# A change to a kernel

A Trainium2 kernel in raw Bass. Each change is traced through the code before it is run; then its result is given, and at the end why.

## The inputs

From the reference program:

~~~python
kernel_name = 'mk_gnn_resnorm_d4_gnn_r16_e42ae9'
~~~

The reference program's inputs, by name, type and shape:

~~~text
x: float32 [6250, 128]
src: int32 [100000]
dst: int32 [100000]
edge_attr_4: float32 [100000, 4]
edge_attr_8: float32 [100000, 8]
node_vec1: float32 [6250, 1]
L0_gnn_w_lin1_s: float32 [32, 32]
L0_gnn_w_lin1_v: float32 [32, 32]
L0_gnn_fc_w1: float32 [8, 64]
L0_gnn_fc_w2: float32 [64, 128]
L0_gnn_w_lin2_s: float32 [64, 32]
L0_gnn_w_lin2_v: float32 [64, 32]
L1_gnn_W0: float32 [128, 256]
L1_gnn_b0: float32 [256]
L1_gnn_W1: float32 [256, 256]
L1_gnn_b1: float32 [256]
L1_gnn_W2: float32 [256, 256]
L1_gnn_b2: float32 [256]
L1_gnn_W3: float32 [256, 128]
L1_gnn_b3: float32 [128]
L1_gnn_a0: float32 [1]
L1_gnn_a1: float32 [1]
L1_gnn_a2: float32 [1]
L1_gnn_g0: float32 [256]
L1_gnn_beta0: float32 [256]
L1_gnn_g1: float32 [256]
L1_gnn_beta1: float32 [256]
L1_gnn_g2: float32 [256]
L1_gnn_beta2: float32 [256]
L2_gnn_W_self: float32 [128, 128]
L2_gnn_b_self: float32 [128]
L2_gnn_W_neigh: float32 [128, 128]
L2_gnn_b_neigh: float32 [128]
L3_gnn_W_src: float32 [128, 128]
L3_gnn_W_dst: float32 [128, 128]
L3_gnn_att_src: float32 [2, 64]
L3_gnn_att_dst: float32 [2, 64]
L3_gnn_bias: float32 [128]
L3_gnn_prelu_w: float32 [128]
~~~

## The kernel

This version passes the check below. Parts that the changes do not touch are left out, as marked.

~~~python
import numpy as np
import concourse.bass as bass
from concourse import mybir
from contextlib import ExitStack
F32 = mybir.dt.float32
I32 = mybir.dt.int32
F16 = mybir.dt.float16
U32 = mybir.dt.uint32
ALU = mybir.AluOpType
ACT = mybir.ActivationFunctionType
AX = mybir.AxisListType
P = 128
N = 6250
E = 100000
D = 128
HID = 256
MUL = 32
NT = -(-N // P)
NB = NT + 1
LASTN = N - (NT - 1) * P
TC = -(-E // P)
TAIL = E - (TC - 1) * P
PADKEY = NT * P
G8 = 8
NG = 104
RING = 4
NCH = NG * G8
# ... lines 28 to 30 left out
PW = 136
EV, SRC, LO = 128, 131, 132
AW = 260
# ... lines 34 to 44 left out
        self.sem, self.n = sem, 0
class Steps:
    def __init__(self, eng, count):
        self.eng, self.c, self.turn, self.per, self.k = eng, count, None, 0, 0
    def loop(self, turn, per):
        self.turn, self.per, self.k = turn, per, 0
    def end(self, turns):
        assert self.k == self.per, (self.k, self.per)
        self.c.n += turns * self.per
        self.turn = None
# ... lines 55 to 61 left out
    def reached(self):
        return self.c.n if self.turn is None else self.turn * self.per + (self.c.n + self.k)
    def wait(self, but=0):
        self.eng.wait_ge(self.c.sem, self.reached() - but)
class Chip:
    def __init__(self, nc, ctx):
        self.nc, self.ctx = nc, ctx
        sb = self.sb
        self.ps = ctx.enter_context(nc.psum_tensor("ps", [P, 8, 512], F32))
        self.ident = sb("ident", [P, P])
        self.ones = sb("ones", [P, P])
        self.upper = sb("upper", [P, P])
        self.iota = sb("iota", [P, P])
        self.iota_b = sb("iota_b", [P, NB])
        self.eps = sb("eps", [P, 1])
        self.own = sb("own", [P, 1])
        self.x = sb("x", [P, NB, D])
        self.acc = sb("acc", [P, NB, AW])
# ... lines 80 to 82 left out
        self.idx = {k: sb(f"index_{k}", [P, NCH], I32) for k in ("dst", "src")}
        self.lo = {k: sb(f"place_{k}", [P, NCH]) for k in ("dst", "src")}
        self.bin_of = {k: sb(f"bin_of_{k}", [1, NCH], I32) for k in ("dst", "src")}
        self.rows = sb("rows", [P, 2, G8, GW])
        self.hot = sb("hot", [P, 2, G8, P])
        self.pay = sb("pay", [P, 2, G8, PW])
        self.iota_c = self.hot[0:64, 0, :, :].rearrange("p j n -> p (j n)")[:, 0:NCH]
        sem = self.sem
# ... lines 91 to 95 left out
        self.load = sem("load_done")
# ... lines 97 to 104 left out
    def sb(self, name, shape, dt=F32):
        return self.ctx.enter_context(self.nc.sbuf_tensor(name, shape, dt))
    def sem(self, name):
        return Count(self.ctx.enter_context(self.nc.semaphore(name)))
    def hold(self, eng, count, value):
        eng.wait_ge(count.sem, value)
        eng.sem_inc(self.held.sem, 1)
def tiles(ap, n, width):
    return ap.rearrange("(n p) f -> p n f", p=P)
def setup(c, A, s):
    nc = c.nc
    with nc.Block() as block:
        @block.gpsimd
        def _(pool):
# ... lines 119 to 123 left out
            pool.affine_select(out=c.ident[:, :], in_=c.ident[:, :], compare_op=ALU.not_equal, fill=1.0,
                               base=0, pattern=[[-1, P]], channel_multiplier=1)
            pool.affine_select(out=c.upper[:, :], in_=c.upper[:, :], compare_op=ALU.is_ge, fill=1.0,
                               base=0, pattern=[[-1, P]], channel_multiplier=1)
# ... lines 128 to 152 left out
        def _(sp):
            sp.wait_ge(c.dve.sem, 2)
            for k in ("dst", "src"):
                sp.dma_start(s.key[k][:, 0:TC - 1], A[k + "_main"]).then_inc(s.keys_loaded.sem, 16)
                sp.dma_start(s.key[k][0:TAIL, TC - 1:TC], A[k + "_tail"]).then_inc(s.keys_loaded.sem, 16)
            sp.wait_ge(s.keys_loaded.sem, 64)
    c.ready.n = 1
# ... lines 160 to 182 stand in the diff
    st(dve.tensor_copy(s.nch[:, :], s.cj[:, :])).wait()
    st(dve.tensor_tensor_scan(s.inc[:, :], c.ones[:, 0:NB], s.nch[:, :], 0.0, ALU.mult, ALU.add)).wait()
    st(dve.tensor_tensor(s.exc[:, :], s.inc[:, :], s.nch[:, :], ALU.subtract)).wait()
# ... lines 186 to 222 stand in the diff
    pe.matmul(c.ps[:, banks[1], 0:NB], c.upper[:, :], s.cnt[:, :], start=True, stop=True).then_inc(s.summed.sem, 1)
    pe.wait_ge(s.ended.sem, s.ended.n + 1)
    pe.transpose(c.ps[0:NB, banks[2], 0:P], s.inc[:, :], c.ident[:, :]).then_inc(s.turned.sem, 1)
    pe.wait_ge(s.passed.sem, s.passed.n + 1)
    half = NCH // 2
    for i, bank in enumerate((banks[3], banks[0])):
        last = pe.matmul(c.ps[0:1, bank, 0:half], c.ones[0:NT, 0:1], s.past[0:NT, i * half:(i + 1) * half],
# ... lines 230 to 244 stand in the diff
            sort_dve(c, s, dve, "dst", (4, 5, 6, 7))
# ... lines 246 to 271 stand in the diff
        body(0, h)
    with eng.Fori(1, turns - (ahead > 0)) as i:
        for h in range(per):
            body(i, h)
    if ahead:
# ... lines 277 to 282 left out
def after(i, h, by=1, per=2):
# ... lines 284 to 292 left out
def scatter_dst(c, A, s):
# ... lines 294 to 300 left out
    with nc.Block() as block:
        @block.sync
        def _(sp):
            def load(i, h, n):
                q = 2 * i + h
                width = G8 * P if n == G8 else E - SCG * G8 * P
                if not first(i):
                    sp.wait_ge(m.h_mm.sem, q * 2 - 2 + m.h_mm.n)
                sp.dma_start(s.ea8[:, h, 0:width], A["ea8"][:, at(q, G8 * P, 0, width)]).then_inc(m.ea[h].sem, 16)
            all_groups(sp, load)
# ... lines 311 to 337 left out
        def _(dve):
            sort_dve(c, s, dve, "src", (4, 5, 6, 7))
            st = Steps(dve, c.dve)
            st(dve.tensor_copy(s.run[:, :], s.key["dst"][:, :])).wait()
            st(dve.scalar_tensor_tensor(s.run[:, :], s.run[:, :], float(PADKEY), s.run[:, :], ALU.is_lt, ALU.mult)).wait()
            st(dve.scalar_tensor_tensor(s.vsrc, s.run[:, :], 256.0, s.lof["src"], ALU.mult, ALU.add)).wait()
            st(dve.tensor_scalar(s.vsrc, s.vsrc, 1.0, None, ALU.add))
        @block.scalar
        def _(act):
            def payload(i, h, n):
# ... lines 348 to 357 left out
                for b in range(2):
# ... lines 359 to 363 left out
                    for j in range(k):
                        last = nc.scalar.activation(to[:, j, :, 0, :], w4[:, j, :, 0, :], ACT.Copy,
                                                    scale=s.attr[:, at(q, G8, 4 * b + j, 1), 0])
                    last.then_inc(m.copied.sem, 1)
            act.wait_ge(s.prefilled.sem, s.prefilled.n)
# ... lines 369 to 371 left out
        def _(pool):
            pool.wait_ge(s.prefilled.sem, s.prefilled.n)
            for q in range(SCG + 1):
                c.hold(pool, m.copied, m.copied.n + 2 * q + 2)
                for j in range(G8 if q < SCG else REST):
                    t = q * G8 + j
                    pool.indirect_dma_start(s.dst_rows, bass.IndirectOffsetOnAxis(ap=s.pos_i[:, t:t + 1], axis=0),
                                            c.pay[:, q % 2, j, :], None).then_inc(m.sc[q % 2].sem, 16)
# ... lines 380 to 392 left out
        def _(dve):
            st = Steps(dve, c.dve)
            st(dve.tensor_copy(s.kept_place, s.pos["src"]))
            st(dve.tensor_copy(s.kept_value, s.vsrc))
def split_src(c, s, dve):
    st = Steps(dve, c.dve)
    st(dve.memset(s.columns[:, :, TC:NCH], 0.0))
    for i, kept in enumerate((s.kept_place, s.kept_value)):
        st(dve.tensor_copy(s.col_i, kept)).wait()
        st(dve.tensor_scalar(s.col_h, s.col_i, 10, None, ALU.arith_shift_right)).wait()
        st(dve.tensor_scalar(s.col_i, s.col_i, 1023, None, ALU.bitwise_and)).wait()
        st(dve.tensor_copy(s.columns[:, 2 * i, 0:TC], s.col_h))
        st(dve.tensor_copy(s.columns[:, 2 * i + 1, 0:TC], s.col_i)).wait()
def join_src(c, s, dve):
    v, st = c.nc.vector, Steps(dve, c.dve)
    st(v.tensor_copy(s.sum_i, s.sums[:, 1, :])).wait()
    st(v.tensor_scalar(s.sum_h, s.sum_i, 8, None, ALU.arith_shift_right))
    st(v.tensor_scalar(s.sum_i, s.sum_i, 255, None, ALU.bitwise_and)).wait()
    st(v.tensor_copy(s.sums[:, 1, :], s.sum_h))
    st(v.tensor_scalar(c.lo["src"][:, :], s.sum_i, -1.0, None, ALU.add)).wait()
    st(v.scalar_tensor_tensor(c.idx["src"][:, :], s.sums[:, 0, :], 4.0, s.sums[:, 1, :], ALU.mult, ALU.add))
def load_bins(c, eng, k, q):
    _, vals = c.nc.values_load_multi_w_load_instructions(
        c.bin_of[k][0:1, at(q, G8, 0, G8)], engines=[eng], min_val=0, max_val=NB - 1,
        skip_runtime_bounds_check_because="the sort makes them from 0 to NB - 1")
    return vals
PLACES = 3
def lay_places(c, act, bank=PLACES):
    act.activation(c.ps[:, bank, 0:P], c.iota[:, :], ACT.Copy).then_inc(c.places_laid.sem, 1)
def wait_places(c, dve):
    dve.wait_ge(c.places_laid.sem, c.places_laid.n + 1)
def one_hot(c, h, places):
    c.nc.vector.tensor_tensor(c.hot[:, h, :, :], c.ps[:, PLACES, 0:P].unsqueeze(1).broadcast_to([P, G8, P]),
                              places.broadcast_to([P, G8, P]), ALU.is_equal).then_inc(c.hot_ready.sem, 1)
# ... lines 427 to 430 left out
    to = c.acc[:, bass.ds(bin_, 1), 0:width]
    c.nc.vector.tensor_tensor(to, to, product, ALU.add).then_inc(c.added.sem, 1)
def end_pass(c, per):
    c.mm.n += NCH
    c.added.n += NCH
    c.hot_ready.n += NG
    c.places_laid.n += 1
    for g in c.gathered[0:per]:
        g.n += 16 * NCH // per
# ... lines 440 to 446 stand in the diff
    scaled_in = lambda b, t, j: c.ps[:, 4 + 2 * b:6 + 2 * b, (j % 4) * 3 * MUL:(j % 4 + 1) * 3 * MUL] if t is None else \
        c.ps[:, 4 + 2 * b + t, 0:4 * 3 * MUL].rearrange("p (j a u) -> p j a u", j=4, a=3)
    plain_in = lambda b: c.ps[:, 4 + 2 * b:6 + 2 * b, 4 * 3 * MUL:4 * 4 * MUL].rearrange("p t (j u) -> p t j u", j=4)
    with nc.Block() as block:
        @block.sync
        def _(sp):
            def load(i, r):
# ... lines 454 to 457 left out
                sp.dma_start(s.pay4[:, r, :, :], rows3[:, at(q, G8, 0, G8), :]).then_inc(m.pay[r].sem, 16)
            written_out(NG, load, RING)
        @block.scalar
        def _(act):
            def indices(i, r):
                q = RING * i + r
                act.wait_ge(m.pay[r].sem, i * 16 + (m.pay[r].n + 16))
                nc.scalar.activation(c.idx["dst"][:, at(q, G8, 0, G8)], s.pay4[:, r, :, SRC],
                                     ACT.Copy).then_inc(c.idx_ready.sem, 1)
                nc.scalar.activation(c.lo["dst"][:, at(q, G8, 0, G8)], s.pay4[:, r, :, LO],
                                     ACT.Copy).then_inc(m.kept.sem, 1)
            def scaled(i, r):
# ... lines 470 to 472 left out
                act.wait_ge(m.pay[r].sem, i * 16 + (m.pay[r].n + 16))
                for j in range(G8):
# ... lines 475 to 481 left out
                    for a in range(3):
                        to = scaled_in(j // 4, None, j)[:, :, a * MUL:(a + 1) * MUL]
                        last = nc.scalar.activation(to, w13, ACT.Copy,
                                                    scale=s.pay4[:, r, j, EV + a:EV + a + 1])
# ... lines 486 to 492 left out
        def _(pool):
            def ready(q):
                c.hold(pool, c.idx_ready, c.idx_ready.n + q + 1)
                if q >= RING:
                    c.hold(pool, m.prod, m.prod.n + 2 * (q - RING + 1))
            gather(c, pool, "dst", table, lambda q, j: rows_of(q % RING)[:, j, :], ready)
        @block.vector
        def _(dve):
            def hot(i, r):
                q = RING * i + r
                dve.wait_ge(m.pay[r].sem, i * 16 + (m.pay[r].n + 16))
# ... lines 504 to 506 left out
            def products(i, r, b, step):
# ... lines 508 to 529 left out
                else:
                    dve.wait_ge(m.dotted.sem, q * 2 + (m.dotted.n + b + 1))
                    nc.vector.tensor_reduce(s.prod4[:, js, 0, 0:MUL], s.dot.rearrange("p j a u -> p j u a"),
                                            AX.X, ALU.add).then_inc(m.prod.sem, 1)
# ... lines 534 to 574 left out
def gather(c, pool, k, table, to, ready, size=G8, per=RING):
# ... lines 576 to 592 left out
def aggregate(c, s, k, table, width, used, columns=(0, 0), before=None, bins=None):
    nc = c.nc
    n0, per = columns
    half, half_group = NCH // 2, G8 // 2
# ... lines 597 to 599 left out
    bank = lambda q, j: (q * G8 + j) % ahead
    last_ = n0 + per * NG == NCH
    with nc.Block() as block:
        @block.scalar
        def _(act):
            def value(q, r, j):
# ... lines 606 to 609 left out
                for i in range(2):
                    last = nc.scalar.activation(s.row_val[:, z, i, :], s.row_hot[:, z, :], ACT.Copy,
                                                scale=s.columns[:, 2 + i, at(q, per, n0 + j, 1)])
# ... lines 613 to 633 left out
        def _(pool):
            def ready(q):
                if q >= 2 * RING:
                    c.hold(pool, c.mm, c.mm.n + (q - 2 * RING + 1) * half_group)
            to = lambda q, j: row_of(c, s, q // 2 % RING, (q % 2) * half_group + j, used)[:, 0:width]
            gather(c, pool, k, table, to, ready, half_group, 2 * RING)
        @block.vector
        def _(dve):
# ... lines 642 to 656 left out
            def own(k):
# ... lines 658 to 685 left out
        def _(pe):
# ... lines 687 to 693 left out
            def turn(k):
                if k >= 2:
                    pe.wait_ge(m.back.sem, m.back.n + k - 1)
                pe.transpose(c.ps[:, 4 + k % 2, 0:P], c.x[:, k, :], c.ident[:, :]).then_inc(m.turned.sem, 1)
            def multiply(k):
                pe.wait_ge(m.back.sem, m.back.n + k + 1)
                if k >= 2:
                    pe.wait_ge(m.taken.sem, m.taken.n + k - 1)
                pe.matmul(c.ps[:, 6 + k % 2, 0:D], s.ut4[:, k % 4, 0:P], s.wself[:, :], start=True,
                          stop=True).then_inc(m.multiplied.sem, 1)
# ... lines 704 to 724 left out
        def _(sp):
            if bins is not None:
                sp.dma_start(bins, c.bin_of["dst"][:, :]).then_inc(m.sent.sem, 16)
                sp.wait_ge(m.sent.sem, m.sent.n + 16)
                sp.dma_start(s.bin_i[:, :], bins[0, :].partition_broadcast(P)).then_inc(m.sent.sem, 16)
                sp.wait_ge(m.sent.sem, m.sent.n + 32)
# ... lines 731 to 739 left out
def node_product(c, s, feed, parts, part_width, products, steps, take):
# ... lines 741 to 748 left out
    with nc.Block() as block:
# ... lines 750 to 770 left out
        def _(pe):
            def turn(k, slot, free):
# ... lines 773 to 808 left out
def one(k):
    return slice(k, k + 1) if isinstance(k, int) else bass.ds(k, 1)
# ... lines 811 to 814 left out
    v, st = c.nc.vector, Steps(dve, c.dve)
# ... lines 816 to 830 left out
def root(c, s, to, src, bias, width=None):
# ... lines 832 to 835 left out
        def _(act):
            if width:
                act.wait_ge(m.moments.sem, m.moments.n + 1)
            nc.scalar.activation(to, src, ACT.Sqrt, bias=bias).then_inc(m.rooted.sem, 1)
        @block.vector
        def _(dve):
            if width:
                moments(c, s, dve, width)
                dve.wait_ge(c.dve.sem, c.dve.n)
                dve.sem_inc(m.moments.sem, 1)
            dve.wait_ge(m.rooted.sem, m.rooted.n + 1)
            Steps(dve, c.dve)(nc.vector.reciprocal(to, to))
    m.rooted.n += 1
    m.moments.n += bool(width)
def normalise(c, s, self_term=False, clear=False, table=None, out=None):
    nc = c.nc
    root(c, s, c.rstd[:, :], c.mv[:, :, 1], c.eps[:, 0:1], D)
    with nc.Block() as block:
# ... lines 854 to 867 left out
        def _(sp):
            for g in range(NSEG):
                sp.wait_ge(s.m.part.sem, s.m.part.n + g + 1)
                src = seg(c.acc, g)[:, :, 0:D] if self_term else seg(c.x, g)
# ... lines 872 to 883 left out
def write_table(c, src, table, width):
    nc = c.nc
    with nc.Block() as block:
        @block.sync
        def _(sp):
            for g in range(NSEG):
                sp.dma_start(tiles(table, NB, width)[:, g * SEGT:(g + 1) * SEGT, :], seg(src, g)).then_inc(c.store.sem, 16)
            sp.wait_ge(c.store.sem, c.store.n + 16 * NSEG)
    c.store.n += 16 * NSEG
def clear_acc(c, value=0.0):
# ... lines 894 to 896 left out
        def _(dve):
            Steps(dve, c.dve)(nc.vector.memset(c.acc[:, :, :], value))
CUTS = (0, 8, 16, 24, 32, 40, 45, NT)
# ... lines 900 to 911 left out
def turn_tiles(c, s, pe, of, parts, weights, width, slots, apart=False):
    m = s.m
    def turn(k):
        if k >= 2:
            pe.wait_ge(m.back.sem, m.back.n + k - 1)
        for a in range(parts):
            last = pe.transpose(c.ps[:, k % 2, a * P:(a + 1) * P], of(k)[:, a * P:(a + 1) * P], c.ident[:, :])
        last.then_inc(m.turned.sem, 1)
# ... lines 920 to 938 left out
def cut_moments(c, s, st, g, width, sign=1.0):
# ... lines 940 to 947 left out
    st.wait(but=1)
# ... lines 949 to 959 left out
def newton(st, y, of, e):
    eng = st.eng
# ... lines 962 to 969 left out
def conv_glue(c, s, l, parts, table, slots):
# ... lines 971 to 975 left out
    with nc.Block() as block:
        @block.tensor
        def _(pe):
            turn_tiles(c, s, pe, node, parts, s.w[l], HID, slots)
        @block.scalar
        def _(act):
# ... lines 982 to 988 left out
            def scale(k):
# ... lines 990 to 1056 left out
        def _(pool):
            st = Steps(pool, c.pool)
            for g in range(NCUT):
                cut_root(c, s, st, g)
        @block.sync
        def _(sp):
            for g in range(NCUT):
                sp.wait_ge(m.part.sem, m.part.n + CUTS[g + 1])
                t = slice(CUTS[g], CUTS[g + 1] if g < NCUT - 1 else NB)
                sp.dma_start(tiles(table, NB, HID)[:, t, :], c.acc[:, t, 0:HID]).then_inc(c.store.sem, 16)
            sp.wait_ge(c.store.sem, c.store.n + 16 * NCUT)
# ... lines 1068 to 1072 left out
def message_glue(c, s, table):
# ... lines 1074 to 1076 left out
    with nc.Block() as block:
        @block.tensor
        def _(pe):
            turn_tiles(c, s, pe, lambda k: c.acc[:, k, 0:HID], 2, s.lin2, 2 * MUL, 2, apart=True)
# ... lines 1081 to 1098 left out
        def _(dve):
# ... lines 1100 to 1112 left out
            for k in range(NT):
# ... lines 1114 to 1117 left out
                bank = 2 + k % 2
# ... lines 1119 to 1151 left out
        def _(sp):
            for g in range(NCUT):
                t = slice(CUTS[g], CUTS[g + 1] if g < NCUT - 1 else NB)
                sp.wait_ge(m.joined.sem, m.joined.n + g + 1)
                sp.dma_start(tiles(table, NB, D)[:, t, :], c.acc[:, t, 0:D]).then_inc(c.store.sem, 16)
            sp.wait_ge(c.store.sem, c.store.n + 16 * NCUT)
# ... lines 1158 to 1170 left out
        def _(pe):
            turn_tiles(c, s, pe, lambda k: c.acc[:, k, 0:HID], 2, s.w3, D, slots)
# ... lines 1173 to 1226 left out
        def _(sp):
            for g in range(NCUT):
                sp.wait_ge(m.part.sem, m.part.n + CUTS[g + 1])
                t = slice(CUTS[g], CUTS[g + 1] if g < NCUT - 1 else NB)
                sp.dma_start(tiles(table, NB, D)[:, t, :], c.x[:, t, :]).then_inc(c.store.sem, 16)
            sp.wait_ge(c.store.sem, c.store.n + 16 * NCUT)
# ... lines 1233 to 1238 left out
def mean_glue(c, s, table):
# ... lines 1240 to 1243 left out
    width = D + HEADS
    shelf = lambda g: s.ex2[g % 2][:, 0:(CUTS[g + 1] - CUTS[g]) * width].rearrange("p (n w) -> p n w", w=width)
    with nc.Block() as block:
        @block.tensor
        def _(pe):
            def turn(k):
                if k >= 2:
                    pe.wait_ge(m.back.sem, m.back.n + k - 1)
                pe.transpose(c.ps[:, k % 2, 0:P], c.acc[:, k, 0:P], c.ident[:, :]).then_inc(m.turned.sem, 1)
            def multiply(k):
                pe.wait_ge(m.back.sem, m.back.n + k + 1)
                if k >= 2:
                    pe.wait_ge(m.taken.sem, m.taken.n + k - 1)
                pe.matmul(c.ps[:, 2 + k % 2, 0:D], s.ut4[:, k % 4, 0:P], s.wneigh[:, :], start=True,
                          stop=True).then_inc(m.multiplied.sem, 1)
# ... lines 1259 to 1281 left out
        def _(act):
            def back(k):
                act.wait_ge(m.turned.sem, m.turned.n + k + 1)
                if k >= 4:
                    act.wait_ge(m.multiplied.sem, m.multiplied.n + k - 3)
                nc.scalar.activation(s.ut4[:, k % 4, 0:P], c.ps[:, k % 2, 0:P], ACT.Copy).then_inc(m.back.sem, 1)
# ... lines 1288 to 1316 left out
        def _(dve):
            st = Steps(dve, c.dve)
            def take(k):
                dve.wait_ge(m.multiplied.sem, m.multiplied.n + k + 1)
                v.scalar_tensor_tensor(part(k), c.ps[:, 2 + k % 2, 0:D], s.rcnt[:, k:k + 1], c.acc[:, k, OWN:OWN + D],
                                       ALU.mult, ALU.add).then_inc(m.taken.sem, 1)
# ... lines 1323 to 1381 left out
def final_glue(c, s, out):
# ... lines 1383 to 1388 left out
    shelf = lambda i, g, at_: s.ex2[i][:, at_ * G8 * D:at_ * G8 * D + (CUTS[g + 1] - CUTS[g]) * D].rearrange(
# ... lines 1390 to 1393 left out
    with nc.Block() as block:
        @block.scalar
        def _(act):
            def divided(g):
                if g >= 3:
                    act.wait_ge(m.joined.sem, m.joined.n + g - 2)
                for k in range(CUTS[g], CUTS[g + 1]):
                    to = ratio(g)[:, k - CUTS[g], :].rearrange("p (h u) -> p h u", h=HEADS)
                    for h in range(HEADS):
                        last = nc.scalar.activation(to[:, h, :], sums[:, k, h, 0:CH], ACT.Copy,
                                                    scale=one_over[:, k, h:h + 1])
# ... lines 1405 to 1449 left out
        def _(pool):
            st = Steps(pool, c.pool)
            for g in range(NCUT):
                t = slice(CUTS[g], CUTS[g + 1])
                cut_root(c, s, st, g)
                pool.wait_ge(m.rooted.sem, m.rooted.n + g + 1)
                pool.tensor_tensor(c.mv[:, t, 0], c.mv[:, t, 0], c.rstd[:, t], ALU.mult).then_inc(m.centred.sem, 1)
        @block.sync
        def _(sp):
            for g in range(NCUT):
                to = min(CUTS[g + 1], NT - 1)
                sp.wait_ge(m.part.sem, m.part.n + g + 1)
                sp.dma_start(full[:, CUTS[g]:to, :], c.x[:, CUTS[g]:to, :]).then_inc(c.store.sem, 16)
            sp.dma_start(out[(NT - 1) * P:N, :], c.x[0:LASTN, NT - 1, :]).then_inc(c.store.sem, 16)
            sp.wait_ge(c.store.sem, c.store.n + 16 * (NCUT + 1))
# ... lines 1465 to 1468 left out
def attend(c, s, table):
# ... lines 1470 to 1472 left out
    width = HEADS * HW
    half = NCH // 2
    places = 7
    bank = lambda j: (5, 6, 4)[j % 3]
# ... lines 1477 to 1481 left out
    with nc.Block() as block:
        @block.scalar
        def _(act):
            def masked(i, r, b):
# ... lines 1486 to 1500 left out
            def turned(i, r):
# ... lines 1502 to 1535 left out
        def _(pool):
            def ready(q):
                if q >= RING:
                    c.hold(pool, m.weighted, m.weighted.n + q - RING + 1)
            gather(c, pool, "dst", table, lambda q, j: ring_rows(c, q % RING, width)[:, j, :], ready)
# ... lines 1541 to 1643 left out
        def _(pe):
            def turn(i, r, j):
                q = RING * i + r
                if j == 0:
                    pe.wait_ge(c.hot_ready.sem, q + (c.hot_ready.n + 1))
                    if not first(q):
                        pe.wait_ge(m.back.sem, q * 2 + m.back.n)
                last = pe.transpose(c.ps[:, 2 + j // 4, (j % 4) * P:(j % 4 + 1) * P], hot_of(r)[:, j, :],
                                    c.ident[:, :])
                if j % 4 == 3:
                    last.then_inc(m.turned.sem, 1)
# ... lines 1655 to 1664 left out
            def look_up(i, r):
                q = RING * i + r
                pe.wait_ge(m.maxed.sem, q + (m.maxed.n + 1))
                for b in range(2):
                    pe.wait_ge(m.back.sem, q * 2 + (m.back.n + b + 1))
# ... lines 1670 to 1716 left out
def prepare_weights(c, s):
    nc = c.nc
    v = nc.vector
    with nc.Block() as block:
        @block.sync
        def _(sp):
            sp.wait_ge(c.store.sem, c.store.n)
        @block.scalar
        def _(act):
            act.wait_ge(c.load.sem, c.load.n)
            nc.scalar.activation(s.sig[:, :], s.sig[:, :], ACT.Exp, scale=-1.0).then_inc(s.m.rooted.sem, 1)
        @block.vector
# ... lines 1729 to 1735 stand in the diff
            st(v.tensor_scalar(s.lin2[:, :], s.lin2[:, :], scale, None, ALU.mult)).wait()
            st(v.tensor_scalar(s.lin2[0:MUL, 0:MUL], s.lin2[0:MUL, 0:MUL], 3 ** -0.5, None, ALU.mult))
            heads = lambda ap: ap.rearrange("p (h u) -> p h u", h=HEADS)
            of = heads(s.wg[:, 0:D + HEADS])
            st(v.tensor_tensor(heads(s.attw[:, 0, :]), of[:, :, 0:CH], heads(s.att[:, 0, :]), ALU.mult))
            st(v.tensor_tensor(s.attw[:, 1, :], s.wdst[:, :], s.att[:, 1, :], ALU.mult)).wait()
            st(v.tensor_reduce(of[:, :, CH], heads(s.attw[:, 0, :]), AX.X, ALU.add))
# ... lines 1743 to 1753 left out
def gnn(nc, A, out, upto=None):
    with ExitStack() as ctx:
        c = Chip(nc, ctx)
        s = Scratch()
        sb = c.sb
        flat = c.acc[:, :, :].rearrange("p n w -> p (n w)")
        at_ = [0]
        def lay(width, dt=F32):
            a = flat[:, at_[0]:at_[0] + width]
            at_[0] += width
            return a if dt is F32 else a.bitcast(dt)
        s.key = {k: lay(TC, I32) for k in ("dst", "src")}
        s.lof = {k: lay(TC) for k in ("dst", "src")}
        s.pos = {k: lay(TC) for k in ("dst", "src")}
        s.binf, s.mask, s.run = (lay(TC) for _ in range(3))
        s.ki = lay(TC, I32)
        s.mask2, s.run2 = lay(TC), lay(TC)
# ... lines 1771 to 1776 stand in the diff
            "p (r j w) -> p r j w", r=4, j=G8)
        s.cnt, s.nch, s.inc, s.exc = (sb(n, [P, NB]) for n in ("bin_count", "bin_chunks", "bin_end", "bin_start"))
# ... lines 1779 to 1784 stand in the diff
        s.prod4 = s.prod[:, :, 0:8 * MUL].rearrange("p j (g u) -> p j g u", g=4)
        s.ex = s.hot_v[:, :, :, :].rearrange("p j a n -> p (j a n)")[:, 0:2 * SEGT * HID].rearrange(
            "p (g n w) -> p g n w", g=2, n=SEGT)
        s.hot_t = s.prod[:, :, :].rearrange("p j a -> p (j a)")[:, 0:G8 * P].rearrange("p (j n) -> p j n", j=G8)
        s.ea8 = s.hot_v[0:8, :, :, :].rearrange("p j a n -> p (j a n)")[:, 0:2 * G8 * P].rearrange(
# ... lines 1790 to 1797 left out
        s.ut4 = s.ut[:, :, :].rearrange("p a n -> p (a n)").rearrange("p (r n) -> p r n", r=4)
        s.ex2 = (s.hot_v[:, :, :, :].rearrange("p j a n -> p (j a n)"),
                 c.pay[:, :, :, :].rearrange("p h j w -> p (h j w)"))
# ... lines 1801 to 1812 left out
        free = s.prod[:, :, :].rearrange("p j a -> p (j a)")
# ... lines 1814 to 1838 left out
        s.lin1 = sb("lin1", [P, P])
        s.fc1 = sb("fc1", [8, 64])
        s.fc2 = sb("fc2", [64, P])
# ... lines 1842 to 1845 left out
        s.gain = [sb(f"gain{l}", [P, HID]) for l in range(3)]
# ... lines 1847 to 1849 left out
        s.wself, s.wneigh = sb("wself", [P, D]), sb("wneigh", [P, D])
        s.bself, s.bneigh = sb("bself", [P, D]), sb("bneigh", [P, D])
        s.wg, s.wdst = sb("wg", [P, D + 4]), sb("wdst", [P, D])
        s.att, s.attw = sb("att", [P, 2, D]), sb("attw", [P, 2, D])
        s.bias, s.prelu = sb("bias", [P, D]), sb("prelu", [P, D])
# ... lines 1855 to 1862 stand in the diff
                     (s.lin2[0:2 * MUL, 2 * MUL:3 * MUL], A["L0_gnn_w_lin2_v"]),
                     (s.lin2[2 * MUL:P, 3 * MUL:4 * MUL], A["L0_gnn_w_lin2_v"]),
                     (s.w[0][:, :], A["L1_gnn_W0"]), (halves(s.w[1]), two(A["L1_gnn_W1"])),
                     (halves(s.w[2]), two(A["L1_gnn_W2"])), (halves(s.w3), two(A["L1_gnn_W3"])),
                     (s.b3[:, :], each(A["L1_gnn_b3"])),
                     (s.wself[:, :], A["WsT"]), (s.wneigh[:, :], A["WnT"]),
                     (s.bself[:, :], each(A["L2_gnn_b_self"])), (s.bneigh[:, :], each(A["L2_gnn_b_neigh"])),
                     (s.wg[:, 0:D + HEADS].rearrange("p (h u) -> p h u", h=HEADS)[:, :, 0:CH],
                      A["L3_gnn_W_src"].rearrange("k (h u) -> k h u", h=HEADS)), (s.wdst[:, :], A["L3_gnn_W_dst"]),
                     (s.att[:, 0, :], each(A["L3_gnn_att_src"].rearrange("h u -> (h u)"))),
# ... lines 1873 to 1883 stand in the diff
        t6 = dram("table_gat", (NB * P, D + HEADS))
# ... lines 1885 to 1890 stand in the diff
        m.h_mm = c.sem("mlp_hidden_multiplied")
        m.silu = c.sem("mlp_hidden_ready")
        m.w_mm = c.sem("mlp_weights_multiplied")
        m.copied = c.sem("payload_ready")
        m.masked = c.sem("masks_ready")
# ... lines 1896 to 1907 left out
        m.turned = c.sem("tile_turned")
        m.back = c.sem("turned_tile_back")
        m.multiplied = c.sem("tile_multiplied")
        m.taken = c.sem("tile_taken")
# ... lines 1912 to 1921 left out
        m.shelf = [c.sem(f"shelf_stored_{h}") for h in range(2)]
        m.shifted = c.sem("segment_shifted")
        m.cut = c.sem("segment_cut")
        m.powered = c.sem("exponential_taken")
        m.joined = c.sem("segment_joined")
# ... lines 1927 to 1932 left out
        m.pay = [c.sem(f"payload_loaded_{r}") for r in range(4)]
        s.bins = nc.dram_tensor("bins_of_chunks", (1, NCH), I32, kind="Internal").ap()
        run(c, A, s, out, (t0, t1, t2, t3, t4, t5, t6), upto)
def run(c, A, s, out, tables, upto):
    nc = c.nc
    t0, t1, t2, t3, t4, t5, t6 = tables
    ps, acc, x = c.ps, c.acc, c.x
    v = nc.vector
    def flat(ap):
        return ap.rearrange("p a b -> p (a b)")
    def dump():
        with nc.Block() as block:
            @block.sync
            def _(sp):
                sp.dma_start(tiles(out[0:(NT - 1) * P, :], 0, 0), x[:, 0:NT - 1, :]).then_inc(c.store.sem, 16)
# ... lines 1948 to 1963 stand in the diff
            v.memset(acc[:, :, :], 0.0)
            Steps(dve, c.dve)(v.memset(s.prod[:, :, :], 1.0))
    messages(c, s, t0)
    message_glue(c, s, t1)
    if upto == 0:
        return dump()
    aggregate(c, s, "dst", t1, D, D, (0, 4), lambda dve: split_src(c, s, dve))
# ... lines 1971 to 1981 left out
        def _(dve):
            st = Steps(dve, c.dve)
            for r in range(2):
                st(v.memset(c.rows[:, :, :, r * (GW // 2) + D:r * (GW // 2) + D + 1], 1.0))
# ... lines 1986 to 2000 left out
    whole = (TC - 1) * P
# ... lines 2002 to 2019 left out
~~~

## The check

Each version is built for the chip and then run in the instruction-level simulator with its race detector on. The run must end, and the outputs must be finite and agree with the reference within bounds. A version can fail by a data race, a semaphore race, a deadlock, NaN or inf, wrong values, a read of memory that it has not written, or a refusal by the build. The simulator fills memory that was never written with NaN and refuses most reads of bytes that still belong to an earlier tile.

## Change 1, to the kernel above

~~~diff
--- before.py
+++ after.py
@@ -160,23 +160,52 @@
     c.pool.n = 3
 def sort_dve(c, s, dve, k, banks):
     key, binf, lof, pos, base = s.key[k], s.binf, s.lof[k], s.pos[k], s.base[k]
-    masks, runs = (s.mask, s.mask2), (s.run, s.run2)
+    masks, runs = (s.mask, s.mask2, s.vsrc), (s.run, s.run2)
+    half = TC // 2
+    split = lambda ap: ap.rearrange("p (a t) -> p a t", a=2)
+    in_banks = lambda b: c.ps[:, b:b + 2, 0:half]
+    value, ones, total = in_banks(banks[2]), c.ps[:, banks[1], 0:1], in_banks(banks[1])
     st = Steps(dve, c.dve)
     st(dve.tensor_scalar(s.ki[:, :], key[:, :], 7, None, ALU.arith_shift_right))
     st(dve.tensor_scalar(s.kl[:, :], key[:, :], P - 1, None, ALU.bitwise_and)).wait()
     st(dve.tensor_copy(binf[:, :], s.ki[:, :]))
     st(dve.tensor_copy(lof, s.kl[:, :])).wait()
-    with dve.Fori(0, NB // 2) as b:
-        st.loop(b, 4)
-        for i in range(2):
-            st.wait(but=1)
-            st(dve.tensor_scalar(masks[i], binf[:, :], c.iota_b[:, bass.ds(b * 2 + i, 1)], None, ALU.is_equal))
-        for i in range(2):
-            st.wait(but=1)
-            st(dve.tensor_reduce(s.cnt[:, bass.ds(b * 2 + i, 1)], masks[i], AX.X, ALU.add))
-    st.end(NB // 2)
+    dve.sem_inc(s.known.sem, 1)
+    st(dve.tensor_scalar(s.kl[:, :], s.ki[:, :], 1, None, ALU.bitwise_and))
+    st(dve.tensor_scalar(s.kh[:, :], s.ki[:, :], 1, None, ALU.arith_shift_right)).wait()
+    st(dve.tensor_copy(s.odd, s.kl[:, :]))
+    st(dve.tensor_copy(s.pair, s.kh[:, :])).wait()
+    st(dve.tensor_scalar(value, split(s.odd), 1023.0, 1.0, ALU.mult, ALU.add))
+    st(dve.memset(ones, 1.0)).wait()
+    def masked(b):
+        st(dve.scalar_tensor_tensor(split(masks[b % 3]), split(s.pair), float(b), value, ALU.is_equal, ALU.mult))
+    def taken(b, but=0):
+        c.hold(dve, c.dve, st.reached() - but)
+        st(dve.copy_predicated(pos[:, :], masks[b % 3].bitcast(U32), runs[b % 2]))
+        st(dve.tensor_copy(s.nch[:, b:b + 1], runs[b % 2][:, TC - 1:TC]))
+    masked(0)
+    for b in range(NB // 2):
+        st.wait()
+        st(dve.tensor_tensor_scan(runs[b % 2], ones.broadcast_to([P, TC]), masks[b % 3], 0.0, ALU.mult, ALU.add))
+        if b + 1 < NB // 2:
+            masked(b + 1)
+        if b:
+            taken(b - 1, 2 if b + 1 < NB // 2 else 1)
+    taken(NB // 2 - 1)
     st.wait()
+    st(dve.tensor_copy(s.ci[:, 0:NB // 2], s.nch[:, 0:NB // 2])).wait()
+    st(dve.tensor_scalar(s.cj[:, 0:NB:2], s.ci[:, 0:NB // 2], 1023, None, ALU.bitwise_and))
+    st(dve.tensor_scalar(s.cj[:, 1:NB:2], s.ci[:, 0:NB // 2], 10, None, ALU.arith_shift_right)).wait()
+    st(dve.tensor_copy(s.cnt[:, :], s.cj[:, :])).wait()
     dve.sem_inc(s.counted.sem, 1)
+    st(dve.tensor_copy(s.ki[:, :], pos[:, :])).wait()
+    st(dve.tensor_scalar(s.kl[:, :], s.ki[:, :], 1023, None, ALU.bitwise_and))
+    st(dve.tensor_scalar(s.kh[:, :], s.ki[:, :], 10, None, ALU.arith_shift_right)).wait()
+    st(dve.tensor_copy(s.run[:, :], s.kl[:, :]))
+    st(dve.tensor_copy(s.mask[:, :], s.kh[:, :])).wait()
+    st(dve.tensor_tensor(s.mask[:, :], s.mask[:, :], s.run[:, :], ALU.subtract)).wait()
+    st(dve.tensor_tensor(s.mask[:, :], s.mask[:, :], s.odd, ALU.mult)).wait()
+    st(dve.tensor_tensor(pos[:, :], s.run[:, :], s.mask[:, :], ALU.add)).wait()
     dve.wait_ge(s.summed.sem, s.summed.n + 1)
     st(dve.tensor_scalar(s.ci[:, :], c.ps[:, banks[0], 0:NB], float(P - 1), None, ALU.add)).wait()
     st(dve.tensor_scalar(s.cj[:, :], s.ci[:, :], 7, None, ALU.arith_shift_right)).wait()
@@ -186,37 +215,55 @@
     dve.sem_inc(s.ended.sem, 1)
     st(dve.tensor_scalar(s.exc[:, :], s.exc[:, :], float(P), -1.0, ALU.mult, ALU.add)).wait()
     st(dve.tensor_tensor(base[:, :], s.exc[:, :], c.ps[:, banks[1], 0:NB], ALU.add)).wait()
+    dve.sem_inc(s.based.sem, 1)
+    if k == "dst":
+        pads(c, s, st, dve)
     dve.wait_ge(s.turned.sem, s.turned.n + 1)
     st(dve.tensor_copy(s.end_t[0:NB, :], c.ps[0:NB, banks[2], 0:1])).wait()
     st(dve.tensor_scalar(s.past[0:NT, :], c.iota_c[0:NT, :], s.end_t[0:NT, 0:1], None, ALU.is_ge)).wait()
     dve.sem_inc(s.passed.sem, 1)
     dve.wait_ge(s.binned.sem, s.binned.n + 1)
-    half = NCH // 2
     for i, bank in enumerate((banks[3], banks[0])):
-        st(dve.tensor_copy(c.bin_of[k][0:1, i * half:(i + 1) * half], c.ps[0:1, bank, 0:half]))
-    ones = c.ps[:, banks[1], 0:1]
-    st(dve.memset(ones, 1.0)).wait()
-    with dve.Fori(0, NB // 2) as b:
-        st.loop(b, 6)
-        for i in range(2):
-            st.wait(but=1)
-            st(dve.tensor_scalar(masks[i], binf[:, :], c.iota_b[:, bass.ds(b * 2 + i, 1)], None, ALU.is_equal))
-        for i in range(2):
-            st.wait(but=1)
-            st(dve.tensor_tensor_scan(runs[i], ones.broadcast_to([P, TC]), masks[i], base[:, bass.ds(b * 2 + i, 1)],
-                                      ALU.mult, ALU.add))
-        for i in range(2):
-            c.hold(dve, c.dve, st.reached() - (1 - i))
-            st(dve.copy_predicated(pos[:, :], masks[i].bitcast(U32), runs[i]))
-    st.end(NB // 2)
+        st(dve.tensor_copy(c.bin_of[k][0:1, i * (NCH // 2):(i + 1) * (NCH // 2)], c.ps[0:1, bank, 0:NCH // 2]))
+    terms = s.terms
+    st(dve.tensor_copy(total, split(pos[:, :])))
+    if k == "src":
+        begins(dve, s, st, k, 0)
+    for b in range(NB):
+        if k == "src":
+            if b + 1 < NB:
+                begins(dve, s, st, k, b + 1)
+            st.wait(but=1 if b + 1 < NB else 0)
+        else:
+            dve.wait_ge(s.begun.sem, s.begun.n + b + 1)
+            st.wait()
+        st(dve.tensor_tensor(total, total, split(terms[b % 3]), ALU.add))
+        if k == "dst":
+            st.wait()
+            dve.sem_inc(s.joined.sem, 1)
     st.wait()
-    st(dve.tensor_copy(s.ki[:, :], pos[:, :])).wait()
+    st(dve.tensor_copy(split(s.ki[:, :]), total)).wait()
     st(dve.tensor_scalar(s.kl[:, :], s.ki[:, :], P - 1, None, ALU.bitwise_and))
     st(dve.tensor_scalar(s.kh[:, :], s.ki[:, :], 7, None, ALU.arith_shift_right)).wait()
     st(dve.tensor_copy(s.run[:, :], s.kl[:, :]))
     st(dve.tensor_copy(s.mask[:, :], s.kh[:, :])).wait()
     to, each = (s.pos_i, NCH) if k == "dst" else (pos, 1024)
     st(dve.scalar_tensor_tensor(to[:, :], s.run[:, :], float(each), s.mask[:, :], ALU.mult, ALU.add)).wait()
+def begins(eng, s, st, k, b):
+    st(eng.tensor_scalar(s.terms[b % 3], s.binf[:, :], float(b), s.base[k][:, b:b + 1], ALU.is_equal, ALU.mult))
+def pads(c, s, st, dve):
+    row, free, none = s.pad_row, s.pad_free, s.pad_none
+    st(dve.tensor_scalar(s.pad_step[:, 0:1], c.own[:, :], 1.0, float(NCH * P), ALU.mult, ALU.add))
+    st(dve.tensor_scalar(s.pad_step[:, 1:2], c.own[:, :], float(NCH), -1.0, ALU.mult, ALU.add))
+    st(dve.tensor_copy(row, s.ci[:, :])).wait()
+    st(dve.scalar_tensor_tensor(free, s.nch[:, :], -float(P), row, ALU.mult, ALU.add))
+    st(dve.tensor_scalar(none, c.iota_b[:, :], float(P), s.pad_step[:, 0:1], ALU.mult, ALU.add)).wait()
+    st(dve.tensor_scalar(free, free, c.own[:, 0:1], None, ALU.is_lt))
+    st(dve.tensor_scalar(row, s.inc[:, :], s.pad_step[:, 1:2], None, ALU.add)).wait()
+    st(dve.tensor_tensor(row, row, none, ALU.subtract)).wait()
+    st(dve.tensor_tensor(row, row, free, ALU.mult)).wait()
+    st(dve.tensor_tensor(s.pad_i, row, none, ALU.add)).wait()
+    dve.sem_inc(s.padded.sem, 1)
 def sort_pe(c, s, pe, banks):
     pe.wait_ge(s.counted.sem, s.counted.n + 1)
     pe.matmul(c.ps[:, banks[0], 0:NB], c.ones[:, :], s.cnt[:, :], start=True, stop=True)
@@ -230,15 +277,20 @@
                          start=True, stop=True)
     last.then_inc(s.binned.sem, 1)
 def end_sort(s):
-    for x in (s.counted, s.summed, s.ended, s.turned, s.passed, s.binned):
+    for x in (s.counted, s.summed, s.ended, s.turned, s.passed, s.binned, s.known, s.based):
         x.n += 1
 def fields(c, s, dve, index, place, of_index, of_place):
     st = Steps(dve, c.dve)
     st(dve.tensor_copy(s.run[:, :], s.key[index][:, :])).wait()
     st(dve.scalar_tensor_tensor(of_index, s.run[:, :], float(PADKEY), s.run[:, :], ALU.is_lt, ALU.mult))
     st(dve.tensor_copy(of_place, s.lof[place])).wait()
-def sort_dst(c, A, s):
+def sort_dst(c, A, s, table):
     nc = c.nc
+    m = s.m
+    shelf = lambda g: s.ex2[0][:, g % 2 * G8 * D:(g % 2 + 1) * G8 * D].rearrange("p (n w) -> p n w", w=D)
+    cuts = list(range(0, NB, G8)) + [NB]
+    ncut = len(cuts) - 1
+    trailing = NCH - TC
     with nc.Block() as block:
         @block.vector
         def _(dve):
@@ -246,26 +298,90 @@
             fields(c, s, dve, "src", "dst", s.fld[:, :, 4], s.fld[:, :, 5])
         @block.tensor
         def _(pe):
+            def turn(k):
+                if k >= 2:
+                    pe.wait_ge(m.back.sem, m.back.n + k - 1)
+                pe.transpose(c.ps[:, k % 2, 0:P], c.x[:, k, :], c.ident[:, :]).then_inc(m.turned.sem, 1)
+            def multiply(k):
+                pe.wait_ge(m.back.sem, m.back.n + k + 1)
+                if k >= 2:
+                    pe.wait_ge(m.taken.sem, m.taken.n + k - 1)
+                pe.matmul(c.ps[:, 2 + k % 2, 0:D], s.ut4[:, k % 4, 0:P], s.lin1[:, :], start=True,
+                          stop=True).then_inc(m.multiplied.sem, 1)
+            pe.wait_ge(s.x_loaded.sem, s.x_loaded.n + 16 * (len(s.first_weights) + 2))
+            turn(0)
+            for k in range(NB):
+                if k + 1 < NB:
+                    turn(k + 1)
+                multiply(k)
             sort_pe(c, s, pe, (4, 5, 6, 7))
         @block.sync
         def _(sp):
+            sp.dma_start(c.x[:, 0:NT - 1, :], tiles(A["x"][0:(NT - 1) * P, :], NT - 1, D)).then_inc(s.x_loaded.sem, 16)
+            sp.dma_start(c.x[0:LASTN, NT - 1, :], A["x"][(NT - 1) * P:N, :]).then_inc(s.x_loaded.sem, 16)
+            for dst, src in s.first_weights:
+                sp.dma_start(dst, src).then_inc(s.x_loaded.sem, 16)
             sp.dma_start(s.attr[:, 0:TC - 1, :], A["ea4_main"]).then_inc(s.attr_loaded.sem, 16)
             sp.dma_start(s.attr[0:TAIL, TC - 1, :], A["ea4_tail"]).then_inc(s.attr_loaded.sem, 16)
             for dst, src in s.weights:
                 sp.dma_start(dst, src).then_inc(c.load.sem, 16)
-            sp.dma_start(c.x[:, 0:NT - 1, :], tiles(A["x"][0:(NT - 1) * P, :], NT - 1, D)).then_inc(c.load.sem, 16)
-            sp.dma_start(c.x[0:LASTN, NT - 1, :], A["x"][(NT - 1) * P:N, :]).then_inc(c.load.sem, 16)
+            for g in range(ncut):
+                sp.wait_ge(m.taken.sem, m.taken.n + cuts[g + 1])
+                sp.dma_start(tiles(table, NB, D)[:, cuts[g]:cuts[g + 1], :], shelf(g)[:, 0:cuts[g + 1] - cuts[g], :]
+                             ).then_inc(m.shelf[g % 2].sem, 16)
+            for h in range(2):
+                sp.wait_ge(m.shelf[h].sem, m.shelf[h].n + 16 * ((ncut + 1 - h) // 2))
         @block.scalar
         def _(act):
-            width = 2 * G8 * PW
-            view = s.dst_rows.rearrange("(p j) w -> p (j w)", p=P)
+            view = s.all_rows.rearrange("(p j) w -> p (j w)", p=P)
             src = c.pay[:, :, :, :].rearrange("p h g w -> p (h g w)")
-            with act.Fori(0, NG // 2) as i:
-                act.dma_start(view[:, bass.ds(i * width, width)], src).then_inc(s.prefilled.sem, 16)
+            for t in range(0, trailing, 2 * G8):
+                n = min(2 * G8, trailing - t)
+                act.dma_start(view[:, (TC + t) * PW:(TC + t + n) * PW], src[:, 0:n * PW]).then_inc(s.prefilled.sem, 16)
+            def back(k):
+                act.wait_ge(m.turned.sem, m.turned.n + k + 1)
+                if k >= 4:
+                    act.wait_ge(m.multiplied.sem, m.multiplied.n + k - 3)
+                nc.scalar.activation(s.ut4[:, k % 4, 0:P], c.ps[:, k % 2, 0:P], ACT.Copy).then_inc(m.back.sem, 1)
+            def take(k):
+                g = k // G8
+                act.wait_ge(m.multiplied.sem, m.multiplied.n + k + 1)
+                if k % G8 == 0 and g >= 2:
+                    act.wait_ge(m.shelf[g % 2].sem, m.shelf[g % 2].n + 16 * (g // 2))
+                nc.scalar.activation(shelf(g)[:, k % G8, :], c.ps[:, 2 + k % 2, 0:D], ACT.Copy,
+                                     scale=MUL ** -0.5).then_inc(m.taken.sem, 1)
+            back(0)
+            for k in range(NB):
+                if k + 1 < NB:
+                    back(k + 1)
+                take(k)
+        @block.gpsimd
+        def _(pool):
+            st = Steps(pool, c.pool)
+            pool.wait_ge(s.padded.sem, s.padded.n + 1)
+            pool.wait_ge(s.prefilled.sem, s.prefilled.n + 16 * -(-trailing // (2 * G8)))
+            for b in range(NB):
+                if b >= 3:
+                    pool.wait_ge(s.joined.sem, s.joined.n + b - 2)
+                begins(pool, s, st, "dst", b)
+                st.wait()
+                pool.sem_inc(s.begun.sem, 1)
+            for b in range(NB):
+                pool.indirect_dma_start(s.dst_rows, bass.IndirectOffsetOnAxis(ap=s.pad_i[:, b:b + 1], axis=0),
+                                        c.pay[:, 0, 0, :], None).then_inc(s.pads_stored.sem, 16)
     end_sort(s)
-    c.load.n += 16 * (len(s.weights) + 2)
-    s.prefilled.n += 16 * (NG // 2)
+    c.load.n += 16 * len(s.weights)
+    s.x_loaded.n += 16 * (len(s.first_weights) + 2)
+    s.prefilled.n += 16 * -(-trailing // (2 * G8))
+    s.pads_stored.n += 16 * NB
     s.attr_loaded.n += 32
+    s.padded.n += 1
+    s.begun.n += NB
+    s.joined.n += NB
+    for x in (m.turned, m.back, m.multiplied, m.taken):
+        x.n += NB
+    for h in range(2):
+        m.shelf[h].n += 16 * ((ncut + 1 - h) // 2)
 def groups(eng, total, body, ahead=0, per=2):
     turns = total // per
     for h in range(per):
@@ -440,7 +556,7 @@
 def messages(c, s, table):
     nc = c.nc
     m = s.m
-    rows3 = s.dst_rows.rearrange("(p j) w -> p j w", p=P)
+    rows3 = s.all_rows.rearrange("(p j) w -> p j w", p=P)
     rows_of = lambda r: ring_rows(c, r, D)
     ahead = 3
     bank = lambda q, j: (q * G8 + j) % ahead
@@ -1729,7 +1845,6 @@
         def _(dve):
             st = Steps(dve, c.dve)
             dve.wait_ge(c.load.sem, c.load.n)
-            st(v.tensor_scalar(s.lin1[:, :], s.lin1[:, :], MUL ** -0.5, None, ALU.mult))
             st(v.tensor_scalar(s.fc1[:, :], s.fc1[:, :], 8 ** -0.5, None, ALU.mult))
             st(v.tensor_scalar(s.fc2[:, :], s.fc2[:, :], SILU_NORM * 64 ** -0.5, None, ALU.mult))
             scale = 0.25 * (2 * MUL) ** -0.5
@@ -1771,6 +1886,9 @@
         s.kl, s.kh = s.mask2.bitcast(I32), s.run2.bitcast(I32)
         s.vsrc = lay(TC)
         s.pos_i = lay(TC, I32)
+        s.pair, s.odd = lay(TC), lay(TC)
+        s.terms = (s.mask, s.mask2, s.vsrc)
+        assert at_[0] <= NB * AW
         s.fld = sb("fld", [P, TC, 6])
         s.attr = s.fld[:, :, 0:4]
         s.pay4 = s.fld[:, :, :].rearrange("p t w -> p (t w)")[:, 0:4 * G8 * PW].rearrange(
@@ -1779,6 +1897,9 @@
         s.ci, s.cj = (sb(n, [P, NB], I32) for n in ("bin_count_i", "bin_chunks_i"))
         s.base = {k: sb(f"base_{k}", [P, NB]) for k in ("dst", "src")}
         s.end_t = sb("end_t", [64, 1])
+        s.pad_row, s.pad_free = sb("pad_row", [P, NB])[:, :], sb("pad_free", [P, NB])[:, :]
+        s.pad_none, s.pad_step = sb("pad_none", [P, NB])[:, :], sb("pad_step", [P, 2])
+        s.pad_i = sb("pad_index", [P, NB], I32)[:, :]
         s.past = c.hot[0:64, 1, :, :].rearrange("p j n -> p (j n)")[:, 0:NCH]
         s.hot_v = sb("hot_v", [P, G8, 3, P])
         s.prod = sb("prod", [P, G8, AW])
@@ -1855,8 +1976,8 @@
         two = lambda ap: ap.rearrange("(a p) n -> p a n", p=P)
         each = lambda ap: ap.partition_broadcast(P)
         halves = lambda t: t[:, :].rearrange("p (a n) -> p a n", a=2)
-        s.weights = [(s.lin1[0:MUL, 0:MUL], A["L0_gnn_w_lin1_s"]),
-                     (s.fc1[:, :], A["L0_gnn_fc_w1"]), (s.fc2[:, :], A["L0_gnn_fc_w2"]),
+        s.first_weights = [(s.lin1[0:MUL, 0:MUL], A["L0_gnn_w_lin1_s"])]
+        s.weights = [(s.fc1[:, :], A["L0_gnn_fc_w1"]), (s.fc2[:, :], A["L0_gnn_fc_w2"]),
                      (s.lin2[0:MUL, 0:MUL], A["L0_gnn_w_lin2_s"][MUL:2 * MUL, :]),
                      (s.lin2[MUL:2 * MUL, 0:MUL], A["L0_gnn_w_lin2_s"][0:MUL, :]),
                      (s.lin2[2 * MUL:P, MUL:2 * MUL], A["L0_gnn_w_lin2_v"]),
@@ -1873,11 +1994,12 @@
                      (s.att[:, 1, :], each(A["L3_gnn_att_dst"].rearrange("h u -> (h u)"))),
                      (s.bias[:, :], each(A["L3_gnn_bias"])), (s.prelu[:, :], each(A["L3_gnn_prelu_w"]))]
         for i in range(3):
-            s.weights += [(s.lin1[MUL + i:P:3, MUL * (i + 1):MUL * (i + 2)], A["L0_gnn_w_lin1_v"]),
-                          (s.b[i][:, :], each(A[f"L1_gnn_b{i}"])), (s.gain[i][:, :], each(A[f"L1_gnn_g{i}"])),
+            s.first_weights += [(s.lin1[MUL + i:P:3, MUL * (i + 1):MUL * (i + 2)], A["L0_gnn_w_lin1_v"])]
+            s.weights += [(s.b[i][:, :], each(A[f"L1_gnn_b{i}"])), (s.gain[i][:, :], each(A[f"L1_gnn_g{i}"])),
                           (s.shift[i][:, :], each(A[f"L1_gnn_beta{i}"])), (s.sig[:, i:i + 1], each(A[f"L1_gnn_a{i}"]))]
         dram = lambda name, shape: nc.dram_tensor(name, shape, F32, kind="Internal").ap()
-        s.dst_rows = dram("dst_rows", (NCH * P, PW))
+        s.dst_rows = dram("dst_rows", (NCH * P + NB * P, PW))
+        s.all_rows = s.dst_rows[0:NCH * P, :]
         t0, t1 = dram("table_lin1", (NB * P, D)), dram("table_gcn0", (NB * P, D))
         t2, t3 = dram("table_gcn1", (NB * P, HID)), dram("table_gcn2", (NB * P, HID))
         t4, t5 = dram("table_gcn3", (NB * P, HID)), dram("table_mean", (NB * P, D))
@@ -1885,6 +2007,10 @@
         s.prefilled = c.sem("rows_prefilled")
         s.attr_loaded = c.sem("edge_vectors_loaded")
         s.keys_loaded = c.sem("keys_loaded")
+        s.x_loaded = c.sem("nodes_loaded")
+        s.pads_stored = c.sem("pads_stored")
+        s.known, s.based = c.sem("bins_known"), c.sem("bins_begin_known")
+        s.padded, s.begun, s.joined = c.sem("pads_known"), c.sem("begins_ready"), c.sem("begins_added")
         s.counted, s.summed, s.ended = c.sem("bins_counted"), c.sem("bins_summed"), c.sem("bins_ended")
         s.turned, s.passed, s.binned = c.sem("ends_turned"), c.sem("ends_passed"), c.sem("chunks_binned")
         m = s.m = Scratch()
@@ -1948,16 +2074,10 @@
                 sp.dma_start(out[(NT - 1) * P:N, :], x[0:LASTN, NT - 1, :]).then_inc(c.store.sem, 16)
                 sp.wait_ge(c.store.sem, c.store.n + 32)
     setup(c, A, s)
-    sort_dst(c, A, s)
+    sort_dst(c, A, s, t0)
     prepare_weights(c, s)
     scatter_dst(c, A, s)
     keep_src(c, s)
-    def feed_x(k, slot):
-        return nc.scalar.activation(s.u[:, slot, 0:D], flat(x[:, one(k), :]), ACT.Copy)
-    def take_rows(st, k, bank):
-        return v.tensor_copy(flat(acc[:, one(k), 0:D]), ps[:, bank, 0:D])
-    node_product(c, s, feed_x, 1, P, [(0, s.lin1[:, :], 0, D, True, True)], 0, take_rows)
-    write_table(c, acc[:, :, 0:D], t0, D)
     with nc.Block() as block:
         @block.vector
         def _(dve):
~~~

### Trace

1. Hunks in order.
- `sort_dve`: the counting and scan loops become 25 paired-bin steps. They use three masks (`mask`, `mask2`, `vsrc`), `value` in PSUM banks 6 and 7, `ones` in bank 5, and `total` in banks 5 and 6. There is a decode of `pos`, then a loop that adds `terms`.
- `begins` and `pads` are new; `pads` makes `pad_i`.
- `end_sort` also counts `known` and `based`.
- `sort_dst`: PE, ACT and SP now do the lin1 product (banks 0 to 3, `shelf` in `hot_v`, `table`). ACT prefills only the trailing chunks. Pool runs `begins` and 50 indirect DMAs from `c.pay[:, 0, 0, :]`.
- `messages` reads `all_rows`.
- `prepare_weights` drops the lin1 scale.
- Allocations: `pair`, `odd`, `terms`, the pad tensors, a longer `dst_rows`, and new semaphores.
- `first_weights` is split out of `weights`; the old lin1 product is removed from `run`.

2. Arithmetic of the paired scan. TC = 782, half = 391, NT = 49, NB = 50, so there are 25 pairs. `value` is 1 for an even bin and 1024 for an odd one. The largest packed count is 782·1024 + 782, below 2^24, so fp32 holds it exactly. `& 1023` and `>> 10` separate the halves, and `low + odd·(high − low)` picks the right one. The 391 columns fit a 512-column bank.

3. Are the mask and run slots safe? At b = 0, `masked(0)` fills slot 0, `st.wait()` passes, the scan writes run 0, and `masked(1)` fills slot 1. At b = 1 the full wait comes before the scan, `masked(2)` fills slot 2, and `taken(0, 2)` reads slot 0 and run 0. At b = 12, `masked(13)` writes slot 1, last read by `taken(10)` in trip 11, and the `st.wait()` that opens trip 12 covers that read. At b = 24 no mask follows, `taken(23, 1)` runs, and then `taken(24)` waits for everything. `kl` is `mask2` and `kh` is `run2`; the `.wait()` after the copies into `odd` and `pair` ends those uses.

4. PSUM reuse. `ones` sits in bank 5 until the scans end. `sort_pe` touches banks 4 and 5 only after `counted`, which follows those waits. `total` overwrites banks 5 and 6 after `binned`, when `base` and `end_t` have been read with waits. The node product uses banks 0 to 3. Each VectorE instruction here takes at most one PSUM tensor input. No conflict appears.

5. Pool `begins` against DVE. `known` and `based` are incremented and no added line waits for them. Does Pool read `binf` or `base` too early? It waits for `padded`, and that increment follows both writes and a full `.wait()` on DVE. Pool writes `mask`, `mask2` and `vsrc` after the decode has finished with them. For b = 3 it waits for `joined` 1, so term 0 has been added; for b = 49 it waits for 47, so term 46 has been added. DVE waits for `begun` b + 1. `pool.wait_ge(s.joined.sem, s.joined.n + b - 2)` settles this.

6. The src variant: at trip b, `begins(b + 1)` is issued and then `st.wait(but=1)` requires term b and add b − 1 to be complete. Slot (b + 1) % 3 was read by add b − 2, already waited for. At b = 49 the wait is full.

7. Pad rows. `row` starts as count + 127; `free` is (count + 127 − 128·nch) < own, the unfilled partitions of the last chunk. The row is own·832 + inc − 1; otherwise it is 106496 + 128·b + own, at most 112895, inside `NCH * P + NB * P`. An empty bin gives 127 < own, which is false. Chunks in use number at least 782, so prefilling columns 782 to 831 covers the rest: 50 columns, four DMAs, and `16 * -(-trailing // (2 * G8))` = 64. Coverage is complete.

8. Node product. `first_weights` has 1 + 3 entries, plus 2 loads of x: the wait for 96 matches. `cuts` gives seven groups; shelf 0 stores 4 and shelf 1 stores 3, as `(ncut + 1 - h) // 2` says. `take` for group 2 waits for 16 on shelf 0, and for group 6 waits for 48. `back(4)` waits for one multiply, `turn(2)` for one `back`, `multiply(2)` for one `taken`. SP, ACT and PE form no cycle: the shelf waits only look back two groups. The clearing of the last x tile stands in lines left out.

9. Removed block: `write_table` waited for the t0 stores; SP's closing loop over `m.shelf` replaces that. The MUL ** -0.5 scale moves to `take`. The 16 printed lays, 16·782 = 12512 columns, stay under 13000. The pad tensors add about 0.8 KiB a partition.

10. Who waits for the pad scatter? The 50 DMAs end in `.then_inc(s.pads_stored.sem, 16)`. The only other use is `s.pads_stored.n += 16 * NB`, which is Python bookkeeping. The semaphore is new and `scatter_dst` is untouched, so no unchanged line can name it. The Pool stream issues the DMAs and ends its block. Does the end of a block wait for DMAs? `prefilled`, `load` and `attr_loaded` are started in this same block, and `prefilled` and `load` have explicit waits later, so those loads are treated as still in flight past the block.

11. What do these DMAs touch? First, they read `c.pay[:, 0, 0, :]`. In `scatter_dst`, Pool scatters from `c.pay[:, q % 2, j, :]` after `m.copied`, so payload 0 is written into that slot, on ACT's `last.then_inc(m.copied.sem, 1)` path. The printed guard is `act.wait_ge(s.prefilled.sem, s.prefilled.n)`, which counts only ACT's four prefill DMAs. These were complete before Pool even issued the pad scatter. The definition of `to` is left out, but Pool's source fixes the bytes. So a write of `c.pay` half 0 is not ordered after the pad DMAs' read.

12. Second, their DRAM writes are read by SP in `messages` through `rows3`, also with no wait on `pads_stored`. Later scatters on the same Pool queue signal `m.sc`; the Trainium skill's DMA page says a SWDGE semaphore write lands after earlier writes of each engine, so that may order the DRAM side. It cannot help step 11: payload 0 goes before any `m.sc` increment. The same page states that the completion semaphore is the ordering a kernel author has.

13. Weighing. The arithmetic, slots, banks and handshakes close. The unwaited pad scatter leaves a write-after-read on `c.pay` with no ordering edge, whatever the timing, and it is met in `scatter_dst` before `messages`. In practice the pad DMAs would probably finish long before, so values might stay right, but a detector of unordered accesses should object. The forecast is a data race. The residual doubt is whether the end of a block orders Pool's DMAs.

Verdict before the run: it fails with a data race (chance of passing: 14 in 100).

### Result

The version passed the check.

## Why change 1 passed

A near version failed with a data race:

~~~text
RaceCondition: Single-core race (core 0)
WRITE(dst_rows) without proper synchronization with prior op WRITE(dst_rows) that updates pads_stored to 16, but this WRITE only waited on pads_stored >= 0. Both are SDMA packets (numbered per (queue, engine) ring, over the whole run, in the order their producers registered them): prior is packet #0 on SWDGE queue 0 (qPoolDynamic) engine 0; current is packet #1 on SWDGE queue 0 (qPoolDynamic) engine 0: same ring (engine 0), but no packet from #0 up to (not including) #1 carries DMB or WB, and a bit on the later packet itself orders nothing before it. Remedy: DMB or WB on the earlier packet (or [cut]
[cut]
~~~

From that version to this one:

~~~diff
--- before.py
+++ after.py
@@ -254,12 +254,14 @@
 def pads(c, s, st, dve):
     row, free, none = s.pad_row, s.pad_free, s.pad_none
-    st(dve.tensor_scalar(none, c.own[:, :], 1.0, float(NCH * P), ALU.mult, ALU.add))
-    st(dve.tensor_scalar(s.pad_step, c.own[:, :], float(NCH - 1), -float(NCH * P + 1), ALU.mult, ALU.add))
+    st(dve.tensor_scalar(s.pad_step[:, 0:1], c.own[:, :], 1.0, float(NCH * P), ALU.mult, ALU.add))
+    st(dve.tensor_scalar(s.pad_step[:, 1:2], c.own[:, :], float(NCH), -1.0, ALU.mult, ALU.add))
     st(dve.tensor_copy(row, s.ci[:, :])).wait()
-    st(dve.scalar_tensor_tensor(free, s.nch[:, :], -float(P), row, ALU.mult, ALU.add)).wait()
+    st(dve.scalar_tensor_tensor(free, s.nch[:, :], -float(P), row, ALU.mult, ALU.add))
+    st(dve.tensor_scalar(none, c.iota_b[:, :], float(P), s.pad_step[:, 0:1], ALU.mult, ALU.add)).wait()
     st(dve.tensor_scalar(free, free, c.own[:, 0:1], None, ALU.is_lt))
-    st(dve.tensor_scalar(row, s.inc[:, :], s.pad_step[:, 0:1], None, ALU.add)).wait()
+    st(dve.tensor_scalar(row, s.inc[:, :], s.pad_step[:, 1:2], None, ALU.add)).wait()
+    st(dve.tensor_tensor(row, row, none, ALU.subtract)).wait()
     st(dve.tensor_tensor(row, row, free, ALU.mult)).wait()
-    st(dve.tensor_scalar(s.pad_i, row, none[:, 0:1], None, ALU.add)).wait()
+    st(dve.tensor_tensor(s.pad_i, row, none, ALU.add)).wait()
     dve.sem_inc(s.padded.sem, 1)
 def sort_pe(c, s, pe, banks):
@@ -1897,5 +1899,5 @@
         s.end_t = sb("end_t", [64, 1])
         s.pad_row, s.pad_free = sb("pad_row", [P, NB])[:, :], sb("pad_free", [P, NB])[:, :]
-        s.pad_none, s.pad_step = sb("pad_none", [P, 1])[:, :], sb("pad_step", [P, 1])[:, :]
+        s.pad_none, s.pad_step = sb("pad_none", [P, NB])[:, :], sb("pad_step", [P, 2])
         s.pad_i = sb("pad_index", [P, NB], I32)[:, :]
         s.past = c.hot[0:64, 1, :, :].rearrange("p j n -> p (j n)")[:, 0:NCH]
@@ -1997,5 +1999,5 @@
                           (s.shift[i][:, :], each(A[f"L1_gnn_beta{i}"])), (s.sig[:, i:i + 1], each(A[f"L1_gnn_a{i}"]))]
         dram = lambda name, shape: nc.dram_tensor(name, shape, F32, kind="Internal").ap()
-        s.dst_rows = dram("dst_rows", (NCH * P + P, PW))
+        s.dst_rows = dram("dst_rows", (NCH * P + NB * P, PW))
         s.all_rows = s.dst_rows[0:NCH * P, :]
         t0, t1 = dram("table_lin1", (NB * P, D)), dram("table_gcn0", (NB * P, D))
~~~

The riskiest place is the run of 50 pad scatters that Pool issues back to back, with no wait between them, into `dst_rows`. In each DMA, the partitions that own no free slot still need a destination row.

The near version gave them `none` = own + `NCH * P` in a `[P, 1]` tensor, so every DMA sent those partitions to the same 128 spare rows. Its message names two writes of `dst_rows`, packets #0 and #1 of one ring, with `pads_stored >= 0` as the only wait. These are likely the first two pad DMAs.

This version computes `none` from `c.iota_b` times `float(P)` plus `s.pad_step[:, 0:1]`, which is 106496 + 128·b + own. It also lengthens `dst_rows` by `NB * P`, so the largest row is 112895 of 112896. Real pads go to own·832 + inc − 1, and an empty bin has no free partition, so no row is named twice.

The rule comes from the message and the DMA page: a shared ring does not order two writes. Disjoint rows need no order. Only `dst_rows[0:NCH * P]` is read through `all_rows`, so the near version's overlap lay in rows that the printed lines never read back.

The trace in hindsight. Steps 10, 11 and 13 turned "no wait names `pads_stored`" into a forecast race on `c.pay`, with the block boundary left only as a residual doubt. They assumed that the end of a block leaves Pool's DMAs unordered with the next block, and inferred this from explicit waits on `prefilled` and `load`. An extra wait elsewhere does not prove that. The detector does track these DMAs, as the near message shows, yet it reported neither the `c.pay` pair nor the `messages` read of step 12. The passing version still has both uses without a named wait. Likely the block boundary orders them for the checker; which mechanism does so is not shown, and the pass settles nothing about the chip.

Step 7 computed 106496 + 128·b + own but checked only the range and coverage. It never asked whether two of the 50 unwaited DMAs can name one row. The `float(P)` step per bin and the `NB * P` extension, both printed, answer that. Step 2 calls 782·1024 + 782 the largest packed count, but the two halves share 782 edges, so the largest is 782·1024 = 800768; its conclusion stands. The other counts in steps 2 to 9 hold on recount.

To carry over. When several indirect scatters are issued without waits between them, check that the rows are distinct across the DMAs, dump rows for unused partitions included. For Pool's DMAs, a completion semaphore that nothing waits for is a question about the block boundary, not yet a proven race.
